# A change to a kernel

A Trainium2 kernel in raw Bass. Each change is traced through the code before it is run; then its result is given, and at the end why.

## The inputs

From the reference program:

~~~python
kernel_name = 'mk_conv_preact_d4_conv_nchw64_r2_ab813c'
~~~

The reference program's inputs, by name, type and shape:

~~~text
x: float32 [16, 32, 32, 32]
L0_conv_codebooks: float32 [8, 512, 32]
L1_conv_w_hidden: float32 [192, 32]
L1_conv_b_hidden: float32 [192]
L1_conv_w_dw: float32 [192, 3, 3]
L1_conv_b_dw: float32 [192]
L1_conv_w_proj: float32 [32, 64]
L1_conv_b_proj: float32 [32]
L1_conv_ln_w: float32 [64]
L1_conv_ln_b: float32 [64]
L2_conv_w_ud: float32 [32, 32, 9]
L2_conv_b_ud: float32 [32]
L2_conv_w_du: float32 [32, 32, 9]
L2_conv_b_du: float32 [32]
L2_conv_w_lr: float32 [32, 32, 9]
L2_conv_b_lr: float32 [32]
L2_conv_w_rl: float32 [32, 32, 9]
L2_conv_b_rl: float32 [32]
L3_conv_w_off: float32 [18, 32, 3, 3]
L3_conv_b_off: float32 [18]
L3_conv_g_gn_off: float32 [18]
L3_conv_b_gn_off: float32 [18]
L3_conv_w_dsc: float32 [32, 32, 9, 1]
L3_conv_b_dsc: float32 [32]
L3_conv_g_gn: float32 [32]
L3_conv_b_gn: float32 [32]
~~~

## The kernel

This version passes the check below. Parts that the changes do not touch are left out, as marked.

~~~python
from contextlib import ExitStack
import concourse.bass as bass
from concourse import mybir
F32 = mybir.dt.float32
BF16 = mybir.dt.bfloat16
F16 = mybir.dt.float16
U32 = mybir.dt.uint32
ALU = mybir.AluOpType
ACT = mybir.ActivationFunctionType
AX_X = mybir.AxisListType.X
P = 128
B, C, H, W = 16, 32, 32, 32
G = P // C
J = B // G
HW = H * W
BANK = 512
EPS = 1e-5
START = 1
NC, K = 8, 512
HALF = HW // 2
PAIRED = K // 2
CHUNKS = PAIRED // P
TT = HALF // P
TILES = TT * G
UNITS = 2 * J
ALL = UNITS * NC
PARTS = 3
GROUPS = (3, 3, 3, 3, 2, 2)
SLOTS = len(GROUPS)
FIRST = [sum(GROUPS[:k]) for k in range(SLOTS)]
END = [sum(GROUPS[:k + 1]) for k in range(SLOTS)]
# ... lines 32 to 38 stand in the diff
        @block.sync
        def _(sp):
            for s in semaphores:
                sp.sem_inc(s, START)
def block_l0(nc, ps, X, io, const):
    ident16, iota, eps = const["ident16"], const["iota"], const["eps"]
    minus_iota, one, block_ones = const["minus_iota"], const["one"], const["block_ones"]
    with ExitStack() as ctx:
        def t(name, shape, dt=F32):
            return ctx.enter_context(nc.sbuf_tensor("l0_" + name, shape, dt))
# ... lines 49 to 52 left out
        res = t("res", [P, UNITS, HALF])
# ... lines 54 to 66 left out
        cb = t("cb", [P, NC, 2, CHUNKS, C])
        cb_left = t("cb_left", [P, NC, 2, CHUNKS, C])
        cbp = t("cbp", [P, NC, 2, PARTS, CHUNKS, C], BF16)
        cbp_slot = t("cbp_slot", [P, 2, 2, PARTS, CHUNKS, C], BF16)
        gain = t("gain", [P, 2 * WIDE, PAIRED])
        scored = t("scored", [P, 3 * WIDE, PAIRED])
        top = t("top", [P, 2, TILES])
# ... lines 74 to 82 stand in the diff
        s_codes = sem("codes")
        s_ct0 = sem("ct_first")
        s_ct = sem("ct_rest")
        s_cb = sem("cb")
# ... lines 87 to 92 left out
        s_pick_slot = [sem("pick_slot_even"), sem("pick_slot_odd")]
# ... lines 94 to 98 left out
        s_res = sem("res")
# ... lines 100 to 106 left out
        s_ib = sem("ib")
        s_away = sem("away")
        s_near = sem("near_onehot")
        s_far = {e: sem("far_onehot_" + e) for e in sorted(set(FAR))}
        s_steps = sem("step_picked")
        s_step = sem("step")
        s_middle = sem("middle_picked")
        s_off = sem("off_middle")
        s_product = sem("product")
        s_side = sem("side")
        s_sign = sem("sign")
        s_signed = sem("signed")
        s_out = sem("out")
        s_alone = sem("alone")
        FARS = {e: [g for g in range(G) if FAR[g] == e] for e in sorted(set(FAR))}
        def back(w, i, par, n):
            v = w - n
            if isinstance(v, int) and not 0 <= v < ALL:
                return None
            return v, (i - n) % UNITS, par if i >= n else 1 - par
        def periods(eng, period, drain):
            for i in range(UNITS):
                period(i, i, True, 0, None)
            with eng.Fori(0, (NC - 2) // 2) as q:
                for u in range(2):
                    for i in range(UNITS):
                        period(q * (2 * UNITS) + (UNITS * (1 + u) + i), i, True, 1 - u, q + 1)
            for i in range(UNITS):
                period(ALL - UNITS + i, i, True, 1, NC // 2)
            for i in range(drain):
                period(ALL + i, i, False, 0, None)
# ... lines 138 to 177 left out
        def _(pe):
            pe.wait_ge(s_square, START + 2)
            pe.wait_ge(s_in, START + 16 * INPUTS)
            for a in range(2):
                mm = pe.matmul(ps[:, 0, :], csq_w[:, a, :], squares[:, a, :], start=(a == 0), stop=(a == 1))
# ... lines 183 to 186 left out
            def scores(w, i, par, k):
                at = WIDE * (k % 2)
# ... lines 189 to 194 left out
                for n in range(FIRST[k], END[k]):
                    rows = slice(C * (n % G), C * (n % G) + C)
# ... lines 197 to 199 left out
                for n in range(FIRST[k], END[k]):
                    rows = slice(C * (n % G), C * (n % G) + C)
                    tt = n // G
                    pe.matmul(ps[:, at + n - FIRST[k], :], res[rows, i, P * tt:P * (tt + 1)],
                              ct_slot[rows, par, :],
                              start=False, stop=True, skip_group_check=True).then_inc(s_score, 1)
            def spread(v, i, g):
                if g == 0:
                    pe.wait_ge(s_idx, START + v + 1)
                if g or not isinstance(v, int) or v > 0:
                    pe.wait_ge(s_ib, START + v * G + g)
                for tt in range(TT):
                    n = G * tt + g
                    mm = pe.matmul(ps[:, SPREAD, P * tt:P * (tt + 1)],
                                   idx16[:, i % 2, n:n + 1].to_broadcast([P, P]), ident16[:],
                                   start=True, stop=True)
                mm.then_inc(s_ibp, 1)
            def pick(i, par, kind, c):
                for a in range(PARTS):
                    for g in range(G):
                        mm = pe.matmul(ps[C * g:C * g + C, PICK, :],
                                       cbp_slot[:, par, kind, a, c, :],
                                       onehot[:, i % 2, g, c, :], start=(c == 0 and a == 0), stop=True,
                                       skip_group_check=True)
# ... lines 224 to 230 stand in the diff
                    if scoring:
# ... lines 232 to 251 stand in the diff
                            pe.wait_ge(s_off, START + mid[0] + 1)
                        else:
# ... lines 254 to 270 stand in the diff
            act.dma_start(const["eps"][:], io["eps"]).then_inc(s_in, 16)
            act.dma_start(pick_csq[:], io["stage_row"]).then_inc(s_row, 16)
            act.dma_start(cb[:].rearrange("p s h a c -> p (s h a c)"),
                          io["codes"].rearrange("p s k c -> p (s k c)")).then_inc(s_cb, 16)
            for name in CONSTS:
                if name != "eps":
# ... lines 277 to 280 left out
            nc.scalar.copy(row_slot[:, 0, :], pick_csq[:, 0, :]).then_inc(s_row, 1)
            nc.scalar.copy(stage_row[:], pick_csq[:]).then_inc(s_row, 1)
            act.wait_ge(s_in, START + 16 * INPUTS)
            for n, js in enumerate((range(1), range(1, J))):
# ... lines 285 to 296 stand in the diff
                for k in range(SLOTS):
                    if scoring:
                        at = WIDE * (k % 2)
# ... lines 300 to 311 stand in the diff
                        nc.scalar.copy(idx16[:, vi % 2, :], idx8[:, vi % 2, :, 0]).then_inc(s_idx, 1)
                    if k >= 2 and early:
# ... lines 314 to 331 stand in the diff
            nc.gpsimd.tensor_tensor(cb_left[:, :, 0], cb[:, :, 1], cb[:, :, 0], ALU.subtract).then_inc(s_cbp, 1)
            nc.gpsimd.tensor_tensor(cb_left[:, :, 1], cb[:, :, 0], cb[:, :, 1], ALU.add).then_inc(s_cbp, 1)
            pool.wait_ge(s_cbp, START + 2)
            nc.gpsimd.tensor_scalar(cb[:, :, 0], cb_left[:, :, 0], 0.5, None, ALU.mult).then_inc(s_cbp, 1)
            nc.gpsimd.tensor_scalar(cb[:, :, 1], cb_left[:, :, 1], -0.5, None, ALU.mult).then_inc(s_cbp, 1)
            count = 4
            left, other = cb, cb_left
            for a in range(PARTS):
# ... lines 340 to 343 left out
                if a + 1 < PARTS:
                    for kind in range(2):
                        pool.wait_ge(s_cbp, START + count)
                        nc.gpsimd.tensor_tensor(other[:, :, kind], left[:, :, kind], cbp[:, :, kind, a],
                                                ALU.subtract).then_inc(s_cbp, 1)
                    count += 2
                    left, other = other, left
            for i in range(UNITS):
                pool.wait_ge(s_res, START + i + 1)
                xi = X[:, i * HALF:(i + 1) * HALF]
                nc.gpsimd.tensor_tensor(xi, xi, res[:, i, :], ALU.add).then_inc(s_kept, 1)
            pool.wait_ge(s_ct, START + 16 * G)
            nc.gpsimd.tensor_tensor(ct[:, :, PAIRED:], ct[:, :, PAIRED:], ct[:, :, :PAIRED],
                                    ALU.subtract).then_inc(s_diff, 1)
            def near(v, i, g):
                pool.wait_ge(s_ib, START + v * G + (g + 1))
                pool.sem_inc(s_alone, 1)
# ... lines 361 to 397 stand in the diff
            nc.vector.tensor_tensor(ct_slot[:, 0, PAIRED:], ct_slot[:, 0, PAIRED:], ct_slot[:, 0, :PAIRED],
                                    ALU.subtract).then_inc(s_diff0, 1)
            dve.wait_ge(s_square, START + 1)
            nc.vector.tensor_tensor(squares[:, :, PAIRED:], squares[:, :, PAIRED:], squares[:, :, :PAIRED],
                                    ALU.subtract).then_inc(s_square, 1)
            def statistics(n, js):
                for j in js:
                    dve.wait_ge(s_x[j], START + 16 * G)
                    for h in range(2):
                        at = j * HW + h * HALF
                        nc.vector.bn_stats(stats[:, j, h, :], X[:, at:at + HALF]).then_inc(s_gn[n], 1)
# ... lines 409 to 411 left out
            def normalise(n, js):
# ... lines 413 to 415 left out
                for j in js:
                    for h in range(2):
                        at = j * HW + h * HALF
                        nc.vector.tensor_scalar(res[:, 2 * j + h, :], X[:, at:at + HALF], mv[:, j, 0:1],
                                                rstd[:, j:j + 1], ALU.subtract, ALU.mult).then_inc(s_res, 1)
            first, rest = range(1), range(1, J)
            statistics(0, first)
# ... lines 423 to 442 left out
            def period(w, i, scoring, par, use):
                early, mid = (back(w, i, par, n) for n in (1, 3))
                for k in range(SLOTS):
                    if k == 0 and early:
                        dve.wait_ge(s_top, START + early[0] * TILES + TILES)
                        dve.sem_inc(s_alone, 1)
                    if k and scoring:
                        dve.wait_ge(s_top, START + w * TILES + END[k - 1])
                        dve.sem_inc(s_alone, 1)
                    if scoring:
                        dve.wait_ge(s_gain, START + w * SLOTS + (k + 1))
                        dve.sem_inc(s_alone, 1)
                        for n in range(FIRST[k], END[k]):
                            m = n - FIRST[k]
                            nc.vector.tensor_tensor_reduce(
                                out=scored[:, WIDE * (k % 3) + m, :], in0=ps[:, WIDE * (k % 2) + m, :PAIRED],
                                in1=gain[:, WIDE * (k % 2) + m, :], scale=1.0, scalar=LOWEST, op0=ALU.add,
                                op1=ALU.max, accum_out=top[:, i % 2, n:n + 1]).then_inc(s_top, 1)
                    if k == 0 and early:
# ... lines 462 to 479 stand in the diff
                nc.vector.tensor_tensor(xi, xi, res[:, i, :], ALU.subtract).then_inc(s_out, 1)
            dve.wait_ge(s_out, START + UNITS)
PATCH = 8
PAIRS = H // PATCH
TOKT = HW // P
HID = 6 * C
QC = 2 * C
PADW = W + 2
TAPROWS = 3 * C + 4
PIX = PATCH * PATCH
PRODS = 4 + 4 * (PIX - 4) // 2
def block_l1(nc, ps, X, io, const):
    ident, eps = const["ident"], const["eps"]
    with ExitStack() as ctx:
        def t(name, shape, dt=F32):
            return ctx.enter_context(nc.sbuf_tensor("l1_" + name, shape, dt))
# ... lines 496 to 502 left out
        rstd = t("rstd", [P, J])
        xpad = t("xpad", [P, J, H + 2, PADW])
        xt = t("xt", [P, 3, 3, HW])
        xi = t("xi", [TAPROWS, 3, G, HW])
# ... lines 507 to 518 stand in the diff
        prod = t("prod", [PRODS, 2, BANK])
        msum = t("msum", [P, TOKT])
        mean = t("mean", [P, TOKT])
        cen = t("cen", [P, TOKT, QC])
        sq = t("sq", [P, TOKT, QC])
        vsum = t("vsum", [P, TOKT])
        pstd = t("pstd", [P, TOKT])
        prstd = t("prstd", [P, TOKT])
        y = [t(f"y{i}", [P, TOKT, QC]) for i in range(4)]
        yt = t("yt", [P, BANK])
# ... lines 529 to 537 left out
        s_xi = [sem(f"xi{g}") for g in range(G)]
        s_conv = sem("conv")
        s_qkv = sem("qkv")
        s_dft = sem("dft")
# ... lines 542 to 544 left out
        s_ln = sem("ln")
        s_sq = sem("sq")
        s_pstd = sem("pstd")
        s_pool = sem("pool")
        s_tr = sem("tr")
        s_yt = sem("yt")
# ... lines 551 to 553 left out
        s_alone = sem("alone")
        LN_STEPS = 7
# ... lines 556 to 564 left out
        def _(sp):
            loads = [(wh, "l1_wh"), (wd, "l1_wd"), (fa, "l1_fa"), (fb, "l1_fb"), (fc, "l1_fc"),
                     (lnw, "l1_lnw"), (lnb, "l1_lnb"), (wp, "l1_wp"), (bp, "l1_bp")]
            for dst, name in loads:
                sp.dma_start(dst[:], io[name]).then_inc(s_in, 16)
            for g in range(G):
                sp.dma_start(xi[3 * C:TAPROWS, :, g, :], io["l1_inside"]).then_inc(s_in, 16)
            sp.wait_ge(s_in, START + 16 * (len(loads) + G))
            def gather(j, after):
                sp.wait_ge(s_xta, START + j * ACT_TAPS + ACT_TAPS)
                sp.sem_inc(s_alone, 1)
                sp.wait_ge(s_xtd, START + j * (9 - ACT_TAPS) + (9 - ACT_TAPS))
                sp.sem_inc(s_alone, 1)
                for g in range(G):
                    if after is not None:
                        sp.wait_ge(s_conv, START + after * (G * PAIRS) + PAIRS * (g + 1))
                    for kx in range(3):
                        sp.dma_start(xi[C * kx:C * kx + C, :, g, :],
                                     xt[C * g:C * g + C, kx, :, :]).then_inc(s_xi[g], 16)
            gather(0, None)
            with sp.Fori(0, J - 1) as j:
                gather(j + 1, j)
            for g in range(G):
                sp.wait_ge(s_xi[g], START + 16 * 3 * J)
        @block.tensor
# ... lines 590 to 598 stand in the diff
                        pe.wait_ge(s_qkv, START + j * (G * PAIRS) + (g * PAIRS + py - 1))
                    for u in range(2):
                        for ky in range(3):
                            at = P * (2 * py + u)
                            mm = pe.matmul(ps[:, py % 2, HID * u:HID * (u + 1)],
                                           xi[:, ky, g, at:at + P], wc[:, ky, :],
                                           start=(ky == 0), stop=(ky == 2))
                    mm.then_inc(s_conv, 1)
# ... lines 607 to 627 stand in the diff
                for py in range(PAIRS):
# ... lines 629 to 662 stand in the diff
                act.wait_ge(s_gn[i], START + 3 * len(js))
                nc.scalar.activation(std[:, js.start:js.stop], mv[:, js.start:js.stop, 1], ACT.Sqrt,
                                     bias=eps[:]).then_inc(s_std, 1)
                if i == 0:
                    act.wait_ge(s_xn, START + 1)
# ... lines 668 to 675 stand in the diff
                                   ps[:, py % 2, 0:2 * HID]).then_inc(s_qkv, 1)
            def copy_yt(g, j):
                act.wait_ge(s_tr, START + j * G + (g + 1))
                act.wait_ge(s_proj, START + j * G + g)
                nc.scalar.copy(yt[:], ps[:, 5, :]).then_inc(s_yt, 1)
            def add_bias(j):
                act.wait_ge(s_proj, START + j * G + G)
                act.wait_ge(s_out, START + j * PAIRS)
                for u in range(2):
                    nc.scalar.activation(biased[:, u, :], ps[:, 6 + u, :], ACT.Identity,
# ... lines 686 to 703 stand in the diff
                            for i in range(G):
# ... lines 705 to 714 stand in the diff
            quarter(J - 1, J - 2, True)
            copy_yt(G - 1, J - 1)
            add_bias(J - 1)
        @block.gpsimd
        def _(pool):
            nc.gpsimd.memset(xpad[:, 0], 0.0).then_inc(s_border, 1)
            nc.gpsimd.memset(xpad[:, 1:], 0.0).then_inc(s_border, 1)
            pool.sem_inc(s_pool, 3 * G)
            pool.wait_ge(s_in, START + 16 * (9 + G))
            with pool.Fori(0, J) as j:
                for g in range(G):
                    v = qkv[:, g, :, 2 * QC:3 * QC]
                    pool.wait_ge(s_ln, START + j * (G * LN_STEPS) + (g * LN_STEPS + 3))
                    nc.gpsimd.tensor_tensor(sq[:], cen[:], cen[:], ALU.mult).then_inc(s_pool, 1)
                    pool.wait_ge(s_ln, START + j * (G * LN_STEPS) + (g * LN_STEPS + 6))
                    nc.gpsimd.tensor_tensor(y[1][:], y[0][:], lnw[:, None, :].to_broadcast([P, TOKT, QC]),
                                            ALU.mult).then_inc(s_pool, 1)
                    pool.wait_ge(s_ln, START + j * (G * LN_STEPS) + (g * LN_STEPS + 7))
                    pool.wait_ge(s_tr, START + j * G + g)
                    nc.gpsimd.tensor_tensor(y[3][:], y[2][:], v, ALU.mult).then_inc(s_pool, 1)
        @block.vector
        def _(dve):
            for i, js in enumerate((range(1), range(1, J))):
                for j in js:
                    for h in range(2):
                        at = j * HW + h * HALF
# ... lines 741 to 748 left out
                for j in js:
                    nc.vector.tensor_scalar(xpad[:, j, 1:H + 1, 1:W + 1],
                                            X[:, j * HW:(j + 1) * HW].rearrange("p (y x) -> p y x", x=W),
                                            mv[:, j, 0:1], rstd[:, j:j + 1], ALU.subtract,
                                            ALU.mult).then_inc(s_xn, 1)
                if i == 0:
# ... lines 755 to 758 left out
                    nc.vector.tensor_tensor(wc[:], wd[:], wh[:, None, :].to_broadcast([TAPROWS, 3, HID]),
                                            ALU.mult).then_inc(s_wc, 1)
            dve.wait_ge(s_xn, START + J)
            def add_output(j):
                xj = X[:, bass.ds(j * HW, HW)].rearrange("p (a r b c) -> p b a r c", r=PATCH, b=PAIRS, c=PATCH)
# ... lines 764 to 766 left out
                    for x in range(2):
                        nc.vector.tensor_tensor(xj[:, 2 * u + x], xj[:, 2 * u + x], src[:, x],
                                                ALU.add).then_inc(s_out, 1)
# ... lines 770 to 776 stand in the diff
                    base = g * LN_STEPS
                    patches = ps[:, 4, :].rearrange("p (t c) -> p t c", c=QC)
                    dve.wait_ge(s_inv, START + j * G + (g + 1))
                    nc.vector.tensor_reduce(msum[:], patches, AX_X, ALU.add).then_inc(s_ln, 1)
                    dve.wait_ge(s_ln, START + j * (G * LN_STEPS) + (base + 1))
                    nc.vector.tensor_scalar(mean[:], msum[:], 1.0 / QC, None, ALU.mult).then_inc(s_ln, 1)
                    dve.wait_ge(s_ln, START + j * (G * LN_STEPS) + (base + 2))
                    nc.vector.tensor_tensor(cen[:], patches, mean[:, :, None].to_broadcast([P, TOKT, QC]),
                                            ALU.subtract).then_inc(s_ln, 1)
                    dve.wait_ge(s_pool, START + j * (3 * G) + (3 * G) + (3 * g + 1))
                    nc.vector.tensor_reduce(vsum[:], sq[:], AX_X, ALU.add).then_inc(s_ln, 1)
                    if not last and g < 2:
                        for i in range(G):
                            dve.wait_ge(s_xi[i], START + j * (16 * 3) + 16 * 3)
                        for n in range(ACT_TAPS + 2 * g, ACT_TAPS + 2 * g + 2):
                            lay_tap(nc.vector.tensor_copy, n, j + 1).then_inc(s_xtd, 1)
                    dve.wait_ge(s_pstd, START + j * G + (g + 1))
                    nc.vector.reciprocal(prstd[:], pstd[:]).then_inc(s_ln, 1)
                    dve.wait_ge(s_ln, START + j * (G * LN_STEPS) + (base + 5))
                    nc.vector.tensor_tensor(y[0][:], cen[:], prstd[:, :, None].to_broadcast([P, TOKT, QC]),
                                            ALU.mult).then_inc(s_ln, 1)
                    dve.wait_ge(s_pool, START + j * (3 * G) + (3 * G) + (3 * g + 2))
                    nc.vector.tensor_tensor(y[2][:], y[1][:], lnb[:, None, :].to_broadcast([P, TOKT, QC]),
                                            ALU.add).then_inc(s_ln, 1)
                    if g == 0 and prev is not None:
# ... lines 802 to 810 left out
BLK = W // G
ROW = BLK + 2
SHIFTS = (-1, 0, 1)
STEPS = H - 1
DIRS = 4
def block_l2(nc, ps, X, io, const):
    ident, eps = const["ident"], const["eps"]
    with ExitStack() as ctx:
        def t(name, shape, dt=F32):
            return ctx.enter_context(nc.sbuf_tensor("l2_" + name, shape, dt))
# ... lines 821 to 829 left out
        rows = t("rows", [P, H, B, ROW])
        columns = t("columns", [P, W, B, ROW])
        wt = t("wt", [P, DIRS, len(SHIFTS), P])
        bias = t("bias", [P, DIRS])
# ... lines 834 to 855 left out
        def bank(turn, n, half):
# ... lines 857 to 861 left out
            first = 4 * BLK // 2 * half + n
# ... lines 863 to 881 left out
        def _(pe):
# ... lines 883 to 886 left out
            for half in range(2):
                pe.wait_ge(s_xn, START + 2 * half + 2)
                for q in range(G):
                    for g in range(G):
                        image = xn[part(g), 2 * half:2 * half + 2].rearrange("p j (y x q) -> p q j y x", q=G, x=BLK)
                        mm = move(2 * g + half, g, q, image[:, q])
# ... lines 893 to 896 left out
            def step(d, i, parity, n):
# ... lines 898 to 902 left out
                for k, shift in enumerate(SHIFTS):
                    mm = pe.matmul(z, wt[:, d, k, :], line(d, previous(d, i), shift), start=False,
# ... lines 905 to 909 left out
            for half in range(2):
                for r in range(G):
                    for q in range(G):
                        at = 1 + BLK // 2 * half
                        mm = move(2 * q + half, q, r, rows[part(q), r::4, :, at:at + BLK // 2].rearrange("p y b x -> p x b y"))
# ... lines 915 to 920 left out
            for half in range(2):
                for g in range(G):
                    for r in range(G):
                        b = J * g + 2 * half
                        mm = move(2 * r + half, r, g, columns[part(r), :, b:b + 2, 1:1 + BLK].rearrange("p x j y -> p j y x"))
# ... lines 926 to 935 left out
        def _(dve):
            dve.sem_inc(s_line, 1)
            for j in range(J):
                for h in range(2):
                    at = j * HW + h * HALF
# ... lines 941 to 953 left out
            def step(d, i, parity, n):
# ... lines 955 to 977 left out
MID = SNAKE // 2
EPITCH = W + 2 * MID
OFFC = SNAKE + 1
POINTS = [k for d in range(1, MID + 1) for k in (MID - d, MID + d)]
ITEMS = [(k, m) for k in POINTS for m in range(abs(k - MID))]
RING = 6
# ... lines 984 to 1004 left out
def block_l3(nc, ps, X, io, const, out):
    eps = const["eps"]
    operands, used = l3_schedule()
    quads = [(n, n2) for _, n, n2 in operands if n2 is not None]
    with ExitStack() as ctx:
        def t(name, shape, dt=F32):
            return ctx.enter_context(nc.sbuf_tensor("l3_" + name, shape, dt))
# ... lines 1012 to 1044 left out
        s_conv = sem("conv")
# ... lines 1046 to 1049 left out
        s_off = sem("off")
# ... lines 1051 to 1059 left out
        s_alone = sem("alone")
        GS = 9
        NI, NO, NQ = len(ITEMS), len(operands), len(quads)
        first = {k: next(n for n, it in enumerate(ITEMS) if it[0] == k) for k in POINTS}
# ... lines 1064 to 1159 left out
        def _(act):
# ... lines 1161 to 1167 left out
            def copy_raw(norm, j, h):
# ... lines 1169 to 1174 left out
                nc.scalar.activation(raw[:, norm, HALF * h:HALF * (h + 1)],
                                     ps[:, 6 + h if norm else 1, :], ACT.Identity,
                                     bias=cols[:, 3 * norm:3 * norm + 1]).then_inc(s_raw[norm], 1)
            def group_std(norm, j):
                act.wait_ge(s_gavg[norm], START + j * 2 + 2)
                nc.scalar.activation(gstat[:, norm, 2:3], ps[:, 1 - norm, 1:2], ACT.Sqrt,
                                     bias=eps[:]).then_inc(s_gstd[norm], 1)
            def offsets(j):
                act.wait_ge(s_gs[0], START + j * GS + GS)
                nc.scalar.activation(off[:, bass.ds(j * HW, HW)], raw[:, 0, :], ACT.Tanh,
                                     bias=gstat[:, 0, 5:6], scale=gstat[:, 0, 4:5]).then_inc(s_off, 1)
            def output(j):
                act.wait_ge(s_gs[1], START + j * GS + GS)
                nc.scalar.activation(y[:], raw[:, 1, :], ACT.Relu, bias=gstat[:, 1, 5:6],
                                     scale=gstat[:, 1, 4:5]).then_inc(s_y, 1)
# ... lines 1190 to 1193 left out
            def quarter(j, prev, last):
                for n, (k, m) in enumerate(ITEMS):
                    c = POINTS.index(k)
                    act.wait_ge(s_cum, START + j * len(POINTS) + (c + 1))
                    for e, sign in enumerate((1.0, -1.0)):
                        act.wait_ge(s_term, START + j * (2 * NI) + max(0, 2 * n + e - 3))
                        b = 2 + 2 * (c % 2)
                        nc.scalar.activation(ramp[:, (2 * n + e) % 4, :],
                                             ps[:, b:b + 2, :].rearrange("p b f -> p (b f)"), ACT.Relu,
                                             bias=minus[:, m:m + 1], scale=sign).then_inc(s_ramp, 1)
# ... lines 1204 to 1250 left out
        def _(dve):
            for i, js in enumerate((range(1), range(1, J))):
                for j in js:
                    for h in range(2):
                        at = j * HW + h * HALF
# ... lines 1256 to 1310 left out
            def quarter(j, prev, last):
                rows = down[:, bass.ds(j, 1)].rearrange("p j y x -> p (j y) x")
# ... lines 1313 to 1340 left out
            with dve.Fori(0, J - 2) as prev:
                quarter(prev + 1, prev, False)
# ... lines 1343 to 1346 left out
CONSTS = ["ident", "ident16", "iota", "eps", "minus_iota", "one", "block_ones", "part_mask", "minus_tiny"]
INPUTS = len(CONSTS) + 1
def dft_matrices(np):
    y, x = np.divmod(np.arange(PIX), PATCH)
    fa, fb, fc, seen = [], [], [], set()
    for v in range(PATCH):
        for u in range(PATCH):
# ... lines 1354 to 1359 left out
            if mirror == (v, u):
                fa, fb, fc = fa + [re], fb + [re], fc + [re / PIX]
            else:
                fa += [re, im, re, im]
# ... lines 1364 to 1374 stand in the diff
    books = np.asarray(inputs["L0_conv_codebooks"])
    a["codes"] = np.ascontiguousarray(books.reshape(NC, 2 * CHUNKS, P, C).transpose(2, 0, 1, 3))
    a["codes_t"] = np.ascontiguousarray(books.transpose(0, 2, 1))
    a["ident"] = np.eye(P, dtype=f)
    a["ident16"] = np.eye(P, dtype=np.float16)
    a["iota"] = (np.arange(P)[:, None] + P * np.arange(CHUNKS)[None, :]).astype(f)
    a["minus_iota"] = -a["iota"]
    a["one"] = np.ones((P, 1), f)
    a["eps"] = np.full((P, 1), EPS, f)
    a["minus_tiny"] = np.full((P, 1), -1e-30, f)
    lane = np.arange(P)
    a["block_ones"] = (lane[:, None] // C == lane[None, :] // C).astype(f)
    part, stage = lane % C // NC, lane % NC
    a["part_mask"] = -np.stack([part >= 1, part >= 2], axis=1).astype(f)
    a["stage_row"] = np.ascontiguousarray(np.broadcast_to(
        ((stage[:, None] == np.arange(NC)) & (part[:, None] < PARTS))[:, :, None], (P, NC, P))).astype(f)
    of_row = 2 * (lane[:, None] // C) + np.arange(2)[None, :]
# ... lines 1392 to 1394 left out
    a["l1_wh"] = np.concatenate([np.tile(wh.T, (3, 1)), np.tile(bh[None], (3, 1)), bdw[None]])
    by_tap = wdw.transpose(2, 1, 0)
    a["l1_wd"] = np.concatenate([np.repeat(by_tap, C, axis=0), by_tap,
                                 np.tile(np.array([0, 1, 0], f)[None, :, None], (1, 1, HID))])
    inside = np.zeros((H + 2, PADW), f)
    inside[1:H + 1, 1:W + 1] = 1
    taps = np.array([[inside[ky:ky + H, kx:kx + W] for ky in range(3)] for kx in range(3)] + [np.ones((3, H, W))])
    a["l1_inside"] = taps.reshape(4, 3, PAIRS, PATCH, PAIRS, PATCH).transpose(0, 1, 2, 4, 3, 5).reshape(
        4, 3, HW).astype(f)
    a["l1_fa"], a["l1_fb"], a["l1_fc"] = dft_matrices(np)
# ... lines 1405 to 1412 stand in the diff
    for d, n in enumerate(names):
        by_tap = np.asarray(inputs["L2_conv_w_" + n]).transpose(2, 1, 0)
        for k, shift in enumerate(SHIFTS):
# ... lines 1416 to 1421 left out
    a["l2_b"] = np.stack([np.tile(np.asarray(inputs["L2_conv_b_" + n]), G) for n in names], axis=1)
    def blocks(w, taps):
        m = np.zeros((G, C, taps, G, C), f)
# ... lines 1425 to 1427 left out
    def column(v):
        m = np.zeros((G, C), f)
# ... lines 1430 to 1433 left out
    a["l3_w_off"] = blocks(g_in["w_off"][:OFFC].reshape(OFFC, C, 9), 9)
    a["l3_w_dsc"] = blocks(g_in["w_dsc"].reshape(C, C, SNAKE), SNAKE)
    a["l3_cols"] = np.stack([column(g_in["b_off"][:OFFC]), column(g_in["g_gn_off"][:OFFC]),
# ... lines 1437 to 1444 left out
    at = np.arange(P)
# ... lines 1446 to 1448 left out
def build_program(nc, io, out):
    with ExitStack() as ctx:
        def t(name, shape, dt=F32):
            return ctx.enter_context(nc.sbuf_tensor(name, shape, dt))
        X = t("X", [P, J * HW])
        ps = ctx.enter_context(nc.psum_tensor("ps", [P, 8, BANK], F32))
# ... lines 1455 to 1471 left out
~~~

## The check

Each version is built for the chip and then run in the instruction-level simulator with its race detector on. The run must end, and the outputs must be finite and agree with the reference within bounds. A version can fail by a data race, a semaphore race, a deadlock, NaN or inf, wrong values, a read of memory that it has not written, or a refusal by the build. The simulator fills memory that was never written with NaN and refuses most reads of bytes that still belong to an earlier tile. The race detector takes semaphore waits and drains, with what follows from them, as order. Queue order serves between TensorE's matmuls and transposes, except in the row-tile case below; on another engine it does not order a compute instruction's write after an earlier compute instruction's read, whatever the distance. It also counts as data races, when nothing orders them, two engines on one PSUM bank and 32-partition quadrant, reads included; two matmuls from different row tiles of one tiling mode into one bank and quadrant; and two Pool instructions in which different Q7 cores both read or both write the same 16 partitions, the cores being counted from each operand's start partition. A wait on an engine's compute instruction covers its earlier compute instructions. Most reads of SBUF or PSUM bytes last written under another tensor's name are refused, padding included.

## Change 1, to the kernel above

~~~diff
--- before.py
+++ after.py
@@ -32,7 +32,9 @@
 WIDE = max(GROUPS)
 MISC = 2 * WIDE
 SPREAD, PICK = MISC, MISC + 1
-FAR = ("dve", "dve", "act", "act")
+FAR = ("pool", "act", "act", "act")
+RING = 4
+DRAIN = 5
 LOWEST = -3.0e38
 def prime(nc, semaphores):
     with nc.Block() as block:
@@ -74,9 +76,9 @@
         idx8 = t("idx8", [P, 2, TILES, 8], U32)
         idx16 = t("idx16", [P, 2, TILES], F16)
         ib16 = t("ib16", [P, 2, G, HALF], F16)
-        away = t("away", [P, 2, HALF], F16)
+        away = t("away", [P, 3, HALF], F16)
         onehot = t("onehot", [P, 2, G, CHUNKS, HALF], BF16)
-        step = t("step", [P, 2, HALF])
+        step = t("step", [P, RING, HALF])
         product = t("product", [P, 2, HALF])
         signed = t("signed", [P, HALF])
         s_x = [sem(f"x{j}") for j in range(J)]
@@ -224,7 +226,6 @@
                 return mm
             def period(w, i, scoring, par, use):
                 early, mid, late = (back(w, i, par, n) for n in (1, 3, 4))
-                fresh = back(w, i, par, 2)
                 if i == 0 and use is not None:
                     pe.wait_ge(s_slot[par], START + use * 32)
                 for k in range(SLOTS):
@@ -232,20 +233,31 @@
                         scores(w, i, par, k)
                     if k == 0 and mid:
                         v, vi, vp = mid
+                        pe.wait_ge(s_near, START + v * G + G)
+                        if vi == 0:
+                            pe.wait_ge(s_pick_slot[vp], START + (16 if use is None else (use + (1 - vp)) * 16))
+                        if not isinstance(v, int) or v > 0:
+                            if late:
+                                pe.wait_ge(s_off, START + v)
+                            if not isinstance(v, int) or v > 1:
+                                pe.wait_ge(s_sign, START + v - 1)
+                        pick(vi, vp, 0, 0)
+                    if k == 1 and mid:
+                        v, vi, vp = mid
                         for e in FARS:
                             pe.wait_ge(s_far[e], START + v * len(FARS[e]) + len(FARS[e]))
                         pick(vi, vp, 0, 1).then_inc(s_steps, 1)
-                    if k == 1 and mid:
-                        v, vi, vp = mid
-                        pe.wait_ge(s_step, START + v + 1)
-                        pick(vi, vp, 1, 0)
                     if k >= 2 and early:
                         v, vi, vp = early
                         spread(v, vi, k - 2)
                     if k == 2 and mid:
                         v, vi, vp = mid
+                        pe.wait_ge(s_step, START + v + 1)
+                        pick(vi, vp, 1, 0)
+                    if k == 3 and mid:
+                        v, vi, vp = mid
                         pick(vi, vp, 1, 1).then_inc(s_middle, 1)
-                    if k == 4 and late:
+                    if k == 5 and late:
                         v, vi, vp = late
                         pe.wait_ge(s_product, START + v + 1)
                         if mid:
@@ -254,17 +266,7 @@
                             pe.wait_ge(s_sign, START + v)
                         pe.matmul(ps[:, PICK, :], block_ones[:], product[:, vi % 2, :],
                                   start=True, stop=True).then_inc(s_side, 1)
-                    if k == 5 and fresh:
-                        v, vi, vp = fresh
-                        pe.wait_ge(s_near, START + v * G + G)
-                        if vi == 0:
-                            pe.wait_ge(s_pick_slot[par], START + (16 if use is None else (use + (1 - par)) * 16))
-                        if late:
-                            pe.wait_ge(s_sign, START + late[0] + 1)
-                        elif mid:
-                            pe.wait_ge(s_off, START + mid[0] + 1)
-                        pick(vi, vp, 0, 0)
-            periods(pe, period, 4)
+            periods(pe, period, DRAIN)
         @block.scalar
         def _(act):
             act.dma_start(csq_w[:], io["csq_w"]).then_inc(s_in, 16)
@@ -285,12 +287,13 @@
                 act.wait_ge(s_gn[n], START + 3 * len(js))
                 nc.scalar.activation(std[:, js.start:js.stop], mv[:, js.start:js.stop, 1], ACT.Sqrt,
                                      bias=eps[:]).then_inc(s_std, 1)
-            def onehot_act(v, i, n):
+            def distance(v, i, n):
                 g = FARS["act"][n]
                 nc.scalar.activation(away[:, n, :], ib16[:, i % 2, g, :], ACT.Abs,
                                      bias=minus_iota[:, 1:2]).then_inc(s_away, 1)
+            def far(v, i, n):
                 act.wait_ge(s_away, START + v * len(FARS["act"]) + (n + 1))
-                nc.scalar.activation(onehot[:, i % 2, g, 1, :], away[:, n, :], ACT.Relu,
+                nc.scalar.activation(onehot[:, i % 2, FARS["act"][n], 1, :], away[:, n, :], ACT.Relu,
                                      bias=one[:], scale=-1.0).then_inc(s_far["act"], 1)
             def period(w, i, scoring, par, use):
                 early, fresh, mid, late = (back(w, i, par, n) for n in (1, 2, 3, 4))
@@ -300,12 +303,12 @@
                         act.wait_ge(s_score, START + w * TILES + END[k])
                         nc.scalar.activation(gain[:, at:at + GROUPS[k], :], ps[:, at:at + GROUPS[k], PAIRED:],
                                              ACT.Relu).then_inc(s_gain, 1)
-                    if k == 0 and mid:
+                    if k == 1 and mid:
                         v, vi, vp = mid
                         act.wait_ge(s_steps, START + v + 1)
-                        if not isinstance(v, int) or v >= 2:
-                            act.wait_ge(s_res, START + v + (UNITS - 1))
-                        nc.scalar.copy(step[:, vi % 2, :], ps[:, PICK, :]).then_inc(s_step, 1)
+                        if not isinstance(v, int) or v >= RING:
+                            act.wait_ge(s_signed, START + v - (RING - 1))
+                        nc.scalar.copy(step[:, vi % RING, :], ps[:, PICK, :]).then_inc(s_step, 1)
                     if k == 1 and early:
                         v, vi, vp = early
                         act.wait_ge(s_found, START + v * TILES + TILES)
@@ -314,18 +317,20 @@
                         v, vi, vp = early
                         act.wait_ge(s_ibp, START + v * G + (k - 1))
                         nc.scalar.copy(ib16[:, vi % 2, k - 2, :], ps[:, SPREAD, :]).then_inc(s_ib, 1)
-                    if k == 1 and fresh:
-                        onehot_act(fresh[0], fresh[1], 0)
-                    if k == 4 and late:
+                    if k == 5 and late:
                         v, vi, vp = late
                         act.wait_ge(s_side, START + v + 1)
-                        if not mid:
+                        if not isinstance(v, int) or v >= 1:
                             act.wait_ge(s_res, START + v + UNITS)
                         nc.scalar.activation(signed[:], ps[:, PICK, :], ACT.Sign,
                                              bias=const["minus_tiny"][:]).then_inc(s_sign, 1)
-                    if k == 5 and fresh:
-                        onehot_act(fresh[0], fresh[1], 1)
-            periods(act, period, 4)
+                    if fresh:
+                        v, vi, vp = fresh
+                        if k % 2:
+                            far(v, vi, k // 2)
+                        else:
+                            distance(v, vi, k // 2)
+            periods(act, period, DRAIN)
         @block.gpsimd
         def _(pool):
             pool.wait_ge(s_cb, START + 16)
@@ -361,37 +366,42 @@
                 nc.gpsimd.tensor_scalar(onehot[:, i % 2, g, 0, :], ib16[:, i % 2, g, :], iota[:, 0:1], None,
                                         ALU.is_equal).then_inc(s_near, 1)
             def period(w, i, scoring, par, use):
-                early, mid, late = (back(w, i, par, n) for n in (1, 3, 4))
+                early, fresh, mid, done = (back(w, i, par, n) for n in (1, 2, 3, 5))
+                if done:
+                    v, vi, vp = done
+                    pool.wait_ge(s_sign, START + v + 1)
+                    pool.sem_inc(s_alone, 1)
+                    nc.gpsimd.tensor_tensor(signed[:], signed[:], step[:, vi % RING, :],
+                                            ALU.mult).then_inc(s_signed, 1)
+                if fresh:
+                    near(fresh[0], fresh[1], 2)
+                if done:
+                    v, vi, vp = done
+                    pool.wait_ge(s_signed, START + v + 1)
+                    pool.sem_inc(s_alone, 1)
+                    nc.gpsimd.tensor_tensor(res[:, vi, :], res[:, vi, :], signed[:],
+                                            ALU.subtract).then_inc(s_res, 1)
+                if fresh:
+                    v, vi, vp = fresh
+                    near(v, vi, 3)
+                    for g in FARS["pool"]:
+                        nc.gpsimd.tensor_scalar(onehot[:, vi % 2, g, 1, :], ib16[:, vi % 2, g, :], iota[:, 1:2],
+                                                None, ALU.is_equal).then_inc(s_far["pool"], 1)
                 if early:
                     v, vi, vp = early
                     if not isinstance(v, int) or v >= 2:
                         pool.wait_ge(s_middle, START + v - 1)
                         pool.sem_inc(s_alone, 1)
                     near(v, vi, 0)
-                    near(v, vi, 1)
                 if mid:
                     v, vi, vp = mid
                     pool.wait_ge(s_off, START + v + 1)
                     pool.sem_inc(s_alone, 1)
-                    nc.gpsimd.tensor_tensor(product[:, vi % 2, :], res[:, vi, :], step[:, vi % 2, :],
+                    nc.gpsimd.tensor_tensor(product[:, vi % 2, :], res[:, vi, :], step[:, vi % RING, :],
                                             ALU.mult).then_inc(s_product, 1)
                 if early:
-                    near(early[0], early[1], 2)
-                if late:
-                    v, vi, vp = late
-                    pool.wait_ge(s_sign, START + v + 1)
-                    pool.sem_inc(s_alone, 1)
-                    nc.gpsimd.tensor_tensor(signed[:], signed[:], step[:, vi % 2, :],
-                                            ALU.mult).then_inc(s_signed, 1)
-                if early:
-                    near(early[0], early[1], 3)
-                if late:
-                    v, vi, vp = late
-                    pool.wait_ge(s_signed, START + v + 1)
-                    pool.sem_inc(s_alone, 1)
-                    nc.gpsimd.tensor_tensor(res[:, vi, :], res[:, vi, :], signed[:],
-                                            ALU.subtract).then_inc(s_res, 1)
-            periods(pool, period, 4)
+                    near(early[0], early[1], 1)
+            periods(pool, period, DRAIN)
         @block.vector
         def _(dve):
             dve.wait_ge(s_ct0, START + 16 * G)
@@ -462,18 +472,12 @@
                         find(early[1], SLOTS - 1)
                     if k and scoring:
                         find(i, k - 1)
-                    if k == 2 and mid:
+                    if k == 3 and mid:
                         v, vi, vp = mid
                         dve.wait_ge(s_middle, START + v + 1)
                         nc.vector.tensor_tensor(res[:, vi, :], res[:, vi, :], ps[:, PICK, :],
                                                 ALU.add).then_inc(s_off, 1)
-                    if k >= 4 and early:
-                        v, vi, vp = early
-                        g = FARS["dve"][k - 4]
-                        dve.wait_ge(s_ib, START + v * G + (g + 1))
-                        nc.vector.tensor_scalar(onehot[:, vi % 2, g, 1, :], ib16[:, vi % 2, g, :], iota[:, 1:2],
-                                                None, ALU.is_equal).then_inc(s_far["dve"], 1)
-            periods(dve, period, 4)
+            periods(dve, period, DRAIN)
             for i in range(UNITS):
                 dve.wait_ge(s_res, START + ALL + i + 1)
                 xi = X[:, i * HALF:(i + 1) * HALF]
@@ -507,12 +511,12 @@
         wh = t("wh", [TAPROWS, HID])
         wd = t("wd", [TAPROWS, 3, HID])
         wc = t("wc", [TAPROWS, 3, HID])
-        fa = t("fa", [P, 2, PRODS])
-        fb = t("fb", [P, 2, PRODS])
+        fa = t("fa", [P, PRODS])
+        fb = t("fb", [P, PRODS])
         fc = t("fc", [PRODS, PIX])
         lnw = t("lnw", [P, QC])
         lnb = t("lnb", [P, QC])
-        wp = t("wp", [P, 2, C])
+        wp = t("wp", [P, C])
         bp = t("bp", [P, 1])
         qkv = t("qkv", [P, G, TOKT, HID])
         qf = t("qf", [PRODS, 2, BANK])
@@ -590,9 +594,10 @@
         def _(pe):
             pe.wait_ge(s_wc, START + 1)
             pe.wait_ge(s_in, START + 16 * (9 + G))
-            def conv(g, j):
-                pe.wait_ge(s_xi[g], START + j * (16 * 3) + 16 * 3)
-                for py in range(PAIRS):
+            def conv(g, j, pairs):
+                if pairs[0] == 0:
+                    pe.wait_ge(s_xi[g], START + j * (16 * 3) + 16 * 3)
+                for py in pairs:
                     if g == 0 and py < 2:
                         pe.wait_ge(s_qkv, START + j * (G * PAIRS))
                     else:
@@ -607,21 +612,21 @@
             def dft(g, j, first):
                 pe.wait_ge(s_qkv, START + j * (G * PAIRS) + (g + 1) * PAIRS)
                 pe.wait_ge(s_prod, START + j * (2 * G) + 2 * g)
-                for h in range(2):
-                    if h == 1:
-                        if not first or g >= 1:
-                            pe.wait_ge(s_ln, START + j * (G * LN_STEPS) + ((g - 1) * LN_STEPS + 3))
-                            pe.wait_ge(s_yt, START + j * G + (g - 1))
-                    for m, at in ((fa, 0), (fb, QC)):
-                        pe.matmul(ps[0:PRODS, 2 + 2 * h + (at > 0), :], m[:, h, :],
-                                  qkv[:, g, :, at:at + QC], start=True, stop=True).then_inc(s_dft, 1)
+                if not first or g >= 1:
+                    pe.wait_ge(s_ln, START + j * (G * LN_STEPS) + ((g - 1) * LN_STEPS + 3))
+                    pe.wait_ge(s_yt, START + j * G + (g - 1))
+                for m, at in ((fa, 0), (fb, QC)):
+                    for h in range(2):
+                        rows = slice(PIX * h, PIX * (h + 1))
+                        pe.matmul(ps[0:PRODS, 2 + 2 * h + (at > 0), :], m[rows, :],
+                                  qkv[rows, g, :, at:at + QC], start=True, stop=True).then_inc(s_dft, 1)
             def inverse(g, j):
                 pe.wait_ge(s_prod, START + j * (2 * G) + (2 * g + 2))
                 for h in range(2):
                     mm = pe.matmul(ps[PIX * h:PIX * (h + 1), 4, :], fc[:], prod[:, h, :],
                                    start=True, stop=True)
                 mm.then_inc(s_inv, 1)
-            def project(g, j, next_dft=True):
+            def turn(g, j, next_dft=True):
                 pe.wait_ge(s_pool, START + j * (3 * G) + (3 * G) + (3 * g + 3))
                 if next_dft:
                     pe.wait_ge(s_prod, START + j * (2 * G) + 2 * (g + 2))
@@ -629,34 +634,38 @@
                     mm = pe.transpose(ps[:, 5, P * py:P * (py + 1)],
                                       y[3][:, 2 * py:2 * py + 2, :].rearrange("p t c -> p (t c)"), ident[:])
                 mm.then_inc(s_tr, 1)
+            def project(g, j):
                 pe.wait_ge(s_yt, START + j * G + (g + 1))
+                pe.sem_inc(s_alone, 1)
                 if g == 0:
                     pe.wait_ge(s_biased, START + j * 2)
+                    pe.sem_inc(s_alone, 1)
                 for u in range(2):
-                    mm = pe.matmul(ps[C * g:C * g + C, 6 + u, :], wp[:, u, :], yt[:],
+                    rows = slice(QC * u, QC * (u + 1))
+                    mm = pe.matmul(ps[C * g:C * g + C, 6 + u, :], wp[rows, :], yt[rows, :],
                                    start=True, stop=True)
                 mm.then_inc(s_proj, 1)
             def quarter(j, prev, last):
                 for g in range(G):
+                    ahead = (g + 1, j) if g + 1 < G else None if last else (0, j + 1)
+                    behind = (g - 1, j) if g else None if prev is None else (G - 1, prev)
                     dft(g, j, prev is None)
-                    if g + 1 < G:
-                        conv(g + 1, j)
-                    elif not last:
-                        conv(0, j + 1)
-                    if last and g == G - 1:
-                        inverse(g, j)
-                    if g:
-                        project(g - 1, j)
-                    elif prev is not None:
-                        project(G - 1, prev)
-                    if not last or g < G - 1:
-                        inverse(g, j)
-            conv(0, 0)
+                    if ahead is not None:
+                        conv(*ahead, (0, 1))
+                    inverse(g, j)
+                    if behind is not None:
+                        turn(*behind)
+                    if ahead is not None:
+                        conv(*ahead, (2, 3))
+                    if behind is not None:
+                        project(*behind)
+            conv(0, 0, (0, 1, 2, 3))
             quarter(0, None, False)
             with pe.Fori(0, J - 2) as prev:
                 quarter(prev + 1, prev, False)
             quarter(J - 1, J - 2, True)
-            project(G - 1, J - 1, False)
+            turn(G - 1, J - 1, False)
+            project(G - 1, J - 1)
         @block.scalar
         def _(act):
             for i, js in enumerate((range(1), range(1, J))):
@@ -668,8 +677,8 @@
                     for n in range(ACT_TAPS):
                         lay_tap(nc.scalar.copy, n, 0).then_inc(s_xta, 1)
             act.wait_ge(s_xn, START + J)
-            def copy_qkv(g, j):
-                for py in range(PAIRS):
+            def copy_qkv(g, j, pairs):
+                for py in pairs:
                     act.wait_ge(s_conv, START + j * (G * PAIRS) + (g * PAIRS + py + 1))
                     act.wait_ge(s_pool, START + j * (3 * G) + 3 * (g + 1))
                     nc.scalar.copy(qkv[:, g, 2 * py:2 * py + 2, :].rearrange("p t c -> p (t c)"),
@@ -686,18 +695,24 @@
                                          bias=bp[:]).then_inc(s_biased, 1)
             def quarter(j, prev, last):
                 for g in range(G):
+                    ahead = (g + 1, j) if g + 1 < G else None if last else (0, j + 1)
+                    behind = (g - 1, j) if g else None if prev is None else (G - 1, prev)
                     for h in range(2):
-                        act.wait_ge(s_dft, START + j * (4 * G) + (4 * g + 2 * h + 1))
+                        act.wait_ge(s_dft, START + j * (4 * G) + (4 * g + h + 1))
                         act.wait_ge(s_prod, START + j * (2 * G) + (max(0, 2 * g - 1 + h) if g else 0))
                         nc.scalar.copy(qf[:, h, :], ps[0:PRODS, 2 + 2 * h, :]).then_inc(s_qf, 1)
-                    if g + 1 < G:
-                        copy_qkv(g + 1, j)
-                    elif not last:
-                        copy_qkv(0, j + 1)
-                    if g:
-                        copy_yt(g - 1, j)
-                    elif prev is not None:
-                        copy_yt(G - 1, prev)
+                    if ahead is not None:
+                        copy_qkv(*ahead, (0, 1))
+                    if behind is not None:
+                        copy_yt(*behind)
+                    if ahead is not None:
+                        copy_qkv(*ahead, (2,))
+                    act.wait_ge(s_ln, START + j * (G * LN_STEPS) + (g * LN_STEPS + 4))
+                    nc.scalar.activation(pstd[:], vsum[:], ACT.Sqrt, bias=eps[:],
+                                         scale=1.0 / QC).then_inc(s_pstd, 1)
+                    if ahead is not None:
+                        copy_qkv(*ahead, (3,))
+                    if g == 0 and prev is not None:
                         add_bias(prev)
                     if not last:
                         if g == 0:
@@ -705,10 +720,7 @@
                                 act.wait_ge(s_xi[i], START + j * (16 * 3) + 16 * 3)
                         for n in range(3 * g, min(3 * g + 3, ACT_TAPS)):
                             lay_tap(nc.scalar.copy, n, j + 1).then_inc(s_xta, 1)
-                    act.wait_ge(s_ln, START + j * (G * LN_STEPS) + (g * LN_STEPS + 4))
-                    nc.scalar.activation(pstd[:], vsum[:], ACT.Sqrt, bias=eps[:],
-                                         scale=1.0 / QC).then_inc(s_pstd, 1)
-            copy_qkv(0, 0)
+            copy_qkv(0, 0, (0, 1, 2, 3))
             quarter(0, None, False)
             with act.Fori(0, J - 2) as prev:
                 quarter(prev + 1, prev, False)
@@ -770,7 +782,7 @@
             def quarter(j, prev, last):
                 for g in range(G):
                     for h in range(2):
-                        dve.wait_ge(s_dft, START + j * (4 * G) + (4 * g + 2 * h + 2))
+                        dve.wait_ge(s_dft, START + j * (4 * G) + (4 * g + h + 3))
                         dve.wait_ge(s_qf, START + j * (2 * G) + (2 * g + h + 1))
                         nc.vector.tensor_tensor(prod[:, h, :], qf[:, h, :], ps[0:PRODS, 3 + 2 * h, :],
                                                 ALU.mult).then_inc(s_prod, 1)
@@ -1364,11 +1376,7 @@
                 fb += [re, im, im, re]
                 fc += [2 * re / PIX, -2 * re / PIX, 2 * im / PIX, 2 * im / PIX]
     fa, fb, fc = (np.array(m).astype(np.float32) for m in (fa, fb, fc))
-    sides = np.zeros((2, P, 2, PRODS), np.float32)
-    for n, m in enumerate((fa, fb)):
-        for h in range(2):
-            sides[n, PIX * h:PIX * (h + 1), h] = m.T
-    return sides[0], sides[1], fc
+    return np.tile(fa.T, (2, 1)), np.tile(fb.T, (2, 1)), fc
 def lay_out(inputs, np):
     f = np.float32
     a = {"x": np.ascontiguousarray(inputs["x"])}
@@ -1405,8 +1413,7 @@
     a["l1_lnw"] = np.tile(np.asarray(inputs["L1_conv_ln_w"])[None], (P, 1))
     a["l1_lnb"] = np.tile(np.asarray(inputs["L1_conv_ln_b"])[None], (P, 1))
     wp = np.asarray(inputs["L1_conv_w_proj"]).T
-    none = np.zeros((QC, C), f)
-    a["l1_wp"] = np.stack([np.concatenate([wp, none]), np.concatenate([none, wp])], axis=1)
+    a["l1_wp"] = np.concatenate([wp, wp])
     a["l1_bp"] = np.tile(np.asarray(inputs["L1_conv_b_proj"]), G)[:, None]
     w = np.zeros((G, C, DIRS, len(SHIFTS), G, C), f)
     names = ("ud", "du", "lr", "rl")
~~~

### Trace

1. Hunks in order.
 - Constants: `FAR` becomes pool, act, act, act; `RING = 4` and `DRAIN = 5` are new.
 - L0 buffers: `away` grows to 3, `step` to `[P, RING, HALF]`.
 - L0 TensorE: the first pick moves to k = 0 with waits on `s_near`, `s_pick_slot`, `s_off` and `s_sign`; the other picks move to k = 1, 2, 3 and the side matmul to k = 5 (bank PICK).
 - L0 ScalarE: distance and far are split; the step copy moves to k = 1, goes to `vi % RING`, and waits on `s_signed`; the sign moves to k = 5.
 - L0 Pool: the signed and residual operations move five periods behind; Pool now does one far one-hot.
 - L0 VectorE: the residual add moves to k = 3; its far one-hots go.
 - L1: `fa`, `fb`, `wp` lose the zero-padded axis; dft and project use rows 0-63 and 64-127; conv is split by pairs, project is split into turn and project; ScalarE's order and the `s_dft` counts follow.
 - Host: `dft_matrices` and `l1_wp` are tiled twice.

2. L1 shapes. PRODS = 4 + 4 * 60 / 2 = 124, so `fa.T` is 64 x 124 and the tile gives 128 x 124, matching `[P, PRODS]`. `np.concatenate([wp, wp])` is 128 x 32, matching `[P, C]`. These close.

3. L1 row tiles. dft sends h = 0 (rows 0-63) to banks 2 and 3, and h = 1 (rows 64-127) to banks 4 and 5. Project sends u = 0 to bank 6 and u = 1 to bank 7. Does one bank receive both row tiles? No. The Trainium skill names that pair as a collision in its PSUM page, and `2 + 2 * h + (at > 0)` and `6 + u` avoid it. Bank 4 also takes the inverse, with 124 rows; the wait on `s_ln` count 7(g-1)+3 separates it from the next dft. Bank 5 also takes the transposes; the `s_yt` wait and `s_prod` 2(g+2) separate both sides.

4. L1 counts. The matmul order is fa h0, fa h1, fb h0, fb h1, so ScalarE needs 4g+h+1 and VectorE 4g+h+3. Both are what the diff writes.

5. L1 deadlock question, middle g. TensorE: dft(g), conv pairs 0 and 1 ahead, inverse(g), turn(g-1), conv 2 and 3, project(g-1). ScalarE: qf, copies 0 and 1, yt(g-1), copy 2, pstd, copy 3. Conv 2 needs copy 0 and conv 3 needs copy 1, both earlier on ScalarE. pstd needs `s_ln` step 4, which needs inverse(g), issued before turn. project(g-1) needs yt. No cycle. `add_bias(prev)` at g = 0 needs project(3, prev), which TensorE issues in that same turn.

6. L0 picks. With J = 4 and UNITS = 8, period w has mid = w-3. Pick at k = 0 waits for near(w-3, 3), issued by Pool in period w-1, and for `s_sign` START + v - 1, that is sign up to v-2 = w-5, issued by ScalarE in period w-1. Bank PICK is free of sign's read and of off(v-1). The k = 2 pick waits on `s_step`, after ScalarE has read the bank. No cycle shows: Pool's signed(w-5) waits on a sign from period w-1, its product waits on off from k = 3 of the same period, and sign(w-4) at k = 5 waits on res(w-5), early in Pool's period w.

7. One-hot slots. ScalarE's far(w-2) overwrites the parity of w-4. ScalarE has by then waited `s_steps` for w-3, which TensorE issues after middle(w-4). It closes.

8. The step ring. What value has `RING` when `block_l0` runs? The diff writes `RING = 4` at module level. Further down, after `ITEMS`, the same module has `RING = 6`, also at module level. A function looks a global up when it is called, and `build_program` calls the blocks after the module has been executed. So `block_l0` sees 6, not 4. The allocation becomes `[P, 6, HALF]`, 12 KiB per partition instead of 4 KiB; the listed L0 tensors are each at most about 16 KiB, and the full total cannot be formed because several lines are left out.

9. Is a ring of 6 harmless? The index is `vi % RING`, with vi in 0..7, not v. The slots for v = 0..7 are 0, 1, 2, 3, 4, 5, 0, 1, and v = 8 (vi = 0) takes slot 0 again, v = 9 slot 1. With 4, which divides 8, reuse is every four units; with 6, v = 8 follows v = 6 in slot 0 at distance two.

10. First trips. v = 6 reuses slot 0 of v = 0: the wait `s_signed` START + 6 - 5 = START + 1 covers signed(0). v = 7 waits START + 2 and covers signed(1). These are ordered. v = 8 waits START + 3, which covers signed 0, 1 and 2 only. The last reader of slot 0 is signed(6).

11. When do the two meet? Step copy of v = 8: ScalarE, period 11, k = 1. signed(6): Pool, period 11, first instruction (done = w-5), reading `step[:, vi % RING, :]` with vi = 6, slot 0. Does another wait order them?
 - ScalarE's `s_steps` for v = 8 needs pick(8) on TensorE, which needs near(8, 3) and Pool's far(8), both in Pool's period 10, after signed(5).
 - TensorE's `s_sign` START + 7 covers sign(6), which comes before signed(6), not after.
 - ScalarE's sign(6) in period 10 waited `s_res` START + 6 + 8, which covers res(5), hence signed(5).
 - `s_off` START + 8 covers off(7), in period 10 on VectorE; it depends on the picks, not on signed(6).
 - Scores of w = 11 depend on the residual of v = 3.
 None reaches signed(6).

12. So ScalarE's write of slot 0 for v = 8 and Pool's read of slot 0 for v = 6 are unordered, on two engines that share only semaphores. The same holds for slot 1 at v = 9 against signed(7), and again at each stage. If the write lands first, the sign is multiplied by the wrong step and values go wrong as well; the detector reports the missing order either way.

13. Weighing. The L1 changes and the other L0 reorderings close. The decisive fault is the name `RING`, rebound to 6 before L0 is built, so `vi % RING` no longer cycles evenly over eight units and the `s_signed` wait guards the wrong reuse distance. It is met in L0, before any L1 code, on every schedule as an unordered pair. The expected outcome is a data race on `step`, with wrong values as the lesser alternative.

Verdict before the run: it fails with a data race (chance of passing: 4 in 100).

### Result

The version failed with a data race.

~~~text
RaceCondition: Single-core race (core 0)
WRITE(l0_step) without proper synchronization with prior op READ(l0_step) which is Pool instruction #96, but this WRITE is only synchronized with Pool instructions through #92.
Prior Instruction I-6566 :  PL TensorTensor out=[dt.float32@l0_signed_set:[[512, 128], [1, 512]]] in=[dt.float32@l0_signed_set:[[512, 128], [1, 512]], dt.float32@l0_step_set:[[3072, 128], [1, 512]]] op=AluOpType.mult  update:S[l0_signed]++1
Current Instruction I-5009 : ACT TensorCopy wait:S[l0_signed]>=R[Activation_tmp_5006] out=[dt.float32@l0_step_set:[[3072, 128], [1, 512]]] in=[dt.float32@ps_set+3584:[[4096, 128], [1, 512]]]  update:S[l0_step]++1
~~~

## Trying a fix

Steps 8 to 12 found it. The refused WRITE is ScalarE's copy into `l0_step`; its stride of 3072 elements is six slots of 512, so `RING` is 6. Pool #96, at slot 0, is `signed` of a unit outside the wait, which reaches only #92. L0 needs its own name for 4.

~~~diff
--- before.py
+++ after.py
@@ -34,5 +34,5 @@
 SPREAD, PICK = MISC, MISC + 1
 FAR = ("pool", "act", "act", "act")
-RING = 4
+STEP_RING = 4
 DRAIN = 5
 LOWEST = -3.0e38
@@ -79,5 +79,5 @@
         away = t("away", [P, 3, HALF], F16)
         onehot = t("onehot", [P, 2, G, CHUNKS, HALF], BF16)
-        step = t("step", [P, RING, HALF])
+        step = t("step", [P, STEP_RING, HALF])
         product = t("product", [P, 2, HALF])
         signed = t("signed", [P, HALF])
@@ -307,7 +307,7 @@
                         v, vi, vp = mid
                         act.wait_ge(s_steps, START + v + 1)
-                        if not isinstance(v, int) or v >= RING:
-                            act.wait_ge(s_signed, START + v - (RING - 1))
-                        nc.scalar.copy(step[:, vi % RING, :], ps[:, PICK, :]).then_inc(s_step, 1)
+                        if not isinstance(v, int) or v >= STEP_RING:
+                            act.wait_ge(s_signed, START + v - (STEP_RING - 1))
+                        nc.scalar.copy(step[:, vi % STEP_RING, :], ps[:, PICK, :]).then_inc(s_step, 1)
                     if k == 1 and early:
                         v, vi, vp = early
@@ -372,5 +372,5 @@
                     pool.wait_ge(s_sign, START + v + 1)
                     pool.sem_inc(s_alone, 1)
-                    nc.gpsimd.tensor_tensor(signed[:], signed[:], step[:, vi % RING, :],
+                    nc.gpsimd.tensor_tensor(signed[:], signed[:], step[:, vi % STEP_RING, :],
                                             ALU.mult).then_inc(s_signed, 1)
                 if fresh:
@@ -398,5 +398,5 @@
                     pool.wait_ge(s_off, START + v + 1)
                     pool.sem_inc(s_alone, 1)
-                    nc.gpsimd.tensor_tensor(product[:, vi % 2, :], res[:, vi, :], step[:, vi % RING, :],
+                    nc.gpsimd.tensor_tensor(product[:, vi % 2, :], res[:, vi, :], step[:, vi % STEP_RING, :],
                                             ALU.mult).then_inc(s_product, 1)
                 if early:
~~~

Four divides the eight units, so every slot is reused at distance four, and the wait for START + v - 3 covers `signed` of unit v - 4 and Pool's earlier product read. The tensor shrinks from 12 to 8 KiB per partition, and the later `RING = 6` stays for its own block. The remaining risk is a second fault behind the first, in the left-out waits of L0 or in the row tiles of L1; the printed counts close, so passing is likely. Chance of passing: 84 in 100.

The patched version passed the check.

The run confirms that a four-slot ring under its own name ends the race; it was not run on a chip. The patch cures the fault and gives up no part of the change. Renaming the later `RING = 6` and its uses would likely serve too, though left-out lines hold them. In the cause, "the wait, which reaches only #92" is inexact: #92 is the limit of all the WRITE's waits; `s_signed` reaches only signed(2).

## Why change 1 failed

The rule comes from the code, as Python: a global is looked up when the function runs. Before the change `step` had two slots by `vi % 2`; two divides eight, and the `s_res` wait covered res(v-2), after signed(v-2). On a chip the result could be harmed too. The Trainium skill's overview says that engines run in parallel, ordered only by semaphores; an early ScalarE write would give Pool the wrong step (not run).

The trace in hindsight. The forecast was right. Step 8 decided it by finding the second `RING`; steps 9 to 11 worked out the reuse and the missing order, and they hold. Recounted: 6 * 512 * 4 bytes is 12 KiB; the 4 KiB in step 8 is the old two-slot `step`, and four slots take 8 KiB. START + 14 covers res(5), START + 7 covers sign(6), START + 8 covers off(7).

Counting Pool's compute instructions, far(8) stands four before signed(6), which agrees with step 11: far(8) is the last Pool work that the copy's waits reach, by `s_steps` through the picks. The patched version settles, for the simulator only, the L1 and pick orders of steps 3 to 7. Step 8 left the space total open because of left-out lines; the build went through.

To carry over. When a change adds a module-level constant, search the whole file for a later assignment of the same name, since functions called afterwards use the last value. To carry over, for a ring indexed by a unit number that wraps, work out which unit last used each slot, across the wrap too: where the ring size does not divide the wrap, the distance is shorter there for some slots, and the guarding wait must still cover that unit's last read.
